# A change to a kernel

A Trainium2 kernel in Tile. Each change is traced through the code before it is run; then its result is given, and at the end why.

## The kernel

This version passes the check below.

~~~python
from contextlib import ExitStack
import concourse.bass as bass
import concourse.tile as tile
from concourse import mybir
from concourse.masks import make_identity
from concourse._compat import with_exitstack
FP = mybir.dt.float32
AF = mybir.ActivationFunctionType
ALU = mybir.AluOpType
AX = mybir.AxisListType
PSUM = bass.MemoryType.PSUM
DRAM = bass.MemoryType.DRAM
@with_exitstack
def kernel_body(
    ctx: ExitStack,
    tc: tile.TileContext,
    x: bass.AP,
    norm_scale: bass.AP,
    in_w: bass.AP,
    in_b: bass.AP,
    conv_w: bass.AP,
    conv_b: bass.AP,
    xproj_w: bass.AP,
    dt_w: bass.AP,
    dt_b: bass.AP,
    A_log: bass.AP,
    D: bass.AP,
    out_w: bass.AP,
    out_b: bass.AP,
    W_uv: bass.AP,
    b_uv: bass.AP,
    gamma: bass.AP,
    beta: bass.AP,
    W_out: bass.AP,
    b_out: bass.AP,
    router_w: bass.AP,
    w_gate: bass.AP,
    w_up: bass.AP,
    w_down: bass.AP,
    out: bass.AP,
):
    nc = tc.nc
    P = 128
    B, T, H = x.shape
    I = out_w.shape[0]
    N = A_log.shape[1]
    R = dt_w.shape[0]
    K = conv_w.shape[0]
    E, _, F = w_gate.shape
    NI = I // P
    GB = 2
    G = GB * T
    NG = B // GB
    NT = G // P
    NC = 4
    XW = R + 2 * N
    FC = [(f, min(P, F - f)) for f in range(0, F, P)]
    NF = len(FC)
    EW = 2 * F + NF * H
    TOP = 2
    NB = (TOP * G - E) // P + E
    SE = W_out.shape[0]
    NE = SE // P
    LN_EPS = 1e-5
    RMS_EPS = 1e-6
    const = ctx.enter_context(tc.tile_pool(name="const", bufs=1))
    resid = ctx.enter_context(tc.tile_pool(name="resid", bufs=NG))
    norm = ctx.enter_context(tc.tile_pool(name="norm", bufs=2))
    mam = ctx.enter_context(tc.tile_pool(name="mam", bufs=1))
    scan = ctx.enter_context(tc.tile_pool(name="scan", bufs=2))
    ffn = ctx.enter_context(tc.tile_pool(name="ffn", bufs=2))
    small = ctx.enter_context(tc.tile_pool(name="small", bufs=3))
    att = ctx.enter_context(tc.tile_pool(name="att", bufs=1))
    dram = ctx.enter_context(tc.tile_pool(name="dram", bufs=2, space=DRAM))
    ps_mm = ctx.enter_context(tc.tile_pool(name="ps_mm", bufs=2, space=PSUM))
    ps_y = ctx.enter_context(tc.tile_pool(name="ps_y", bufs=1, space=PSUM))
    ps_gu = ctx.enter_context(tc.tile_pool(name="ps_gu", bufs=3, space=PSUM))
    ps_dn = ctx.enter_context(tc.tile_pool(name="ps_dn", bufs=1, space=PSUM))
    hbm = ctx.enter_context(tc.tile_pool(name="hbm", bufs=1, space=DRAM))
    def load_x(g):
        t = resid.tile([P, NT, H], FP, tag="x", name=f"x_{g}")
        nc.sync.dma_start(
            t, x[g * GB : (g + 1) * GB].rearrange("b (c p) h -> p (b c) h", p=P)
        )
        return t
    xs = [load_x(0)]
    rows = {}
    vecs = const.tile([32, P], FP, name="vecs")
    nc.vector.memset(vecs, 0.0)
    nrow = 0
    for name, src in (
        ("norm_scale", norm_scale.rearrange("(c p) -> c p", p=P)),
        ("in_b", in_b.rearrange("(c p) -> c p", p=P)),
        ("conv_w", conv_w.rearrange("k (c p) -> (k c) p", p=P)),
        ("conv_b", conv_b.rearrange("(c p) -> c p", p=P)),
        ("dt_b", dt_b.rearrange("(c p) -> c p", p=P)),
        ("D", D.rearrange("(c p) -> c p", p=P)),
        ("b_uv", b_uv.rearrange("(c p) -> c p", p=P)),
        ("gamma", gamma),
        ("beta", beta),
    ):
        n = src.shape[0]
        nc.scalar.dma_start(vecs[nrow : nrow + n, :], src)
        rows[name] = nrow
        nrow += n
    in_w_sb = const.tile([P, in_w.shape[1]], FP, name="in_w_sb")
    nc.sync.dma_start(in_w_sb, in_w)
    xproj_sb = const.tile([P, NI, XW], FP, name="xproj_sb")
    nc.scalar.dma_start(xproj_sb, xproj_w.rearrange("(c p) w -> p c w", p=P))
    dt_w_sb = const.tile([R, I], FP, name="dt_w_sb")
    nc.scalar.dma_start(dt_w_sb, dt_w)
    a_sb = const.tile([P, NI, N], FP, name="a_sb")
    nc.sync.dma_start(a_sb, A_log.rearrange("(c p) n -> p c n", p=P))
    out_w_sb = const.tile([P, NI, H], FP, name="out_w_sb")
    nc.sync.dma_start(out_w_sb, out_w.rearrange("(c p) h -> p c h", p=P))
    out_b_row = const.tile([1, H], FP, name="out_b_row")
    nc.sync.dma_start(out_b_row, out_b.rearrange("(o h) -> o h", o=1))
    xs += [load_x(g) for g in range(1, NG)]
    router_sb = const.tile([P, E], FP, name="router_sb")
    nc.gpsimd.dma_start(router_sb, router_w)
    we_sb = const.tile([P, E, EW], FP, name="we_sb")
    for h0 in range(0, E, E // 2):
        es = slice(h0, h0 + E // 2)
        nc.gpsimd.dma_start(we_sb[:, es, 0:F], w_gate[es].rearrange("e h f -> h e f"))
        nc.gpsimd.dma_start(we_sb[:, es, F : 2 * F], w_up[es].rearrange("e h f -> h e f"))
        for j, (f0, fn) in enumerate(FC):
            d0 = 2 * F + j * H
            nc.gpsimd.dma_start(
                we_sb[:fn, es, d0 : d0 + H],
                w_down[es, f0 : f0 + fn, :].rearrange("e f h -> f e h"),
            )
    we_flat = we_sb.rearrange("p e w -> p (e w)")
    wuv_sb = const.tile([P, W_uv.shape[1]], FP, name="wuv_sb")
    nc.gpsimd.dma_start(wuv_sb, W_uv)
    wout_sb = const.tile([P, NE, H], FP, name="wout_sb")
    nc.gpsimd.dma_start(wout_sb, W_out.rearrange("(c p) h -> p c h", p=P))
    b_v_row = const.tile([1, SE], FP, name="b_v_row")
    nc.gpsimd.dma_start(
        b_v_row, b_uv[SE : 2 * SE].rearrange("(o h) -> o h", o=1)
    )
    b_out_row = const.tile([1, H], FP, name="b_out_row")
    nc.gpsimd.dma_start(b_out_row, b_out.rearrange("(o h) -> o h", o=1))
    ident = const.tile([P, P], FP, name="ident")
    make_identity(nc, ident)
    ones_row = const.tile([1, P], FP, name="ones_row")
    nc.vector.memset(ones_row, 1.0)
    ln_eps = const.tile([P, 1], FP, name="ln_eps")
    nc.vector.memset(ln_eps, LN_EPS)
    rms_eps = const.tile([P, 1], FP, name="rms_eps")
    nc.vector.memset(rms_eps, RMS_EPS)
    zero = const.tile([P, 1], FP, name="zero")
    nc.vector.memset(zero, 0.0)
    rank = const.tile([P, NT, E], FP, name="rank")
    for e in range(E):
        nc.vector.memset(rank[:, :, e : e + 1], float(E - e))
    upper = const.tile([P, P], FP, name="upper")
    nc.gpsimd.memset(upper, 1.0)
    nc.gpsimd.affine_select(
        upper, upper, pattern=[[1, P]], compare_op=ALU.is_gt, fill=0.0,
        base=0, channel_multiplier=-1,
    )
    ones = const.tile([P, P], FP, name="ones")
    nc.vector.memset(ones, 1.0)
    again = const.tile([P, E, NT], FP, name="again")
    nc.vector.memset(again, 1.0)
    nc.vector.memset(again[:, :, 0:1], 0.0)
    full = const.tile([P, NT], FP, name="full")
    for k in range(NT):
        nc.vector.memset(full[:, k : k + 1], float(k * P))
    block_i = const.tile([1, NB], mybir.dt.int32, name="block_i")
    nc.gpsimd.iota(block_i, pattern=[[1, NB]], base=0, channel_multiplier=0)
    block_no = const.tile([1, NB], FP, name="block_no")
    nc.vector.tensor_copy(block_no, block_i)
    slots_in = [hbm.tile([NB * P, H], FP, name=f"slots_in{i}") for i in range(2)]
    slots_out = [hbm.tile([NB * P, H], FP, name=f"slots_out{i}") for i in range(2)]
    blank = const.tile([P, H], FP, name="blank")
    nc.gpsimd.memset(blank, 0.0)
    for d in slots_in:
        nc.sync.dma_start(
            d.rearrange("(b p) h -> p b h", p=P), blank.unsqueeze(1).to_broadcast([P, NB, H])
        )
    inner = [const.tile([P, NF * P], FP, name=f"inner{i}") for i in range(3)]
    for t in inner:
        nc.gpsimd.memset(t[:, F:], 0.0)
    cols_ps = ps_mm.tile([P, 512], FP, tag="mm", name="cols_ps")
    nc.tensor.transpose(cols_ps[:, :32], vecs, ident[:32, :32])
    cols = const.tile([P, 32], FP, name="cols")
    nc.vector.tensor_copy(cols, cols_ps[:, :32])
    def col(name, i=0):
        r = rows[name] + i
        return cols[:, r : r + 1]
    q_gb = const.tile([P, 2], FP, name="q_gb")
    nc.vector.tensor_scalar_mul(q_gb[:, 0:1], col("gamma", 0), 1.0 / T)
    nc.vector.tensor_scalar_mul(q_gb[:, 1:2], col("beta", 0), 1.0 / T)
    nc.scalar.activation(a_sb, a_sb, AF.Exp, bias=zero)
    nc.vector.tensor_scalar_mul(a_sb, a_sb, -1.0)
    def layernorm(xg, name):
        st = small.tile([P, NT, nc.vector.BN_STATS_DIM], FP, tag="st", name=f"st_{name}")
        mv = small.tile([P, NT, nc.vector.BN_AGGR_DIM], FP, tag="mv", name=f"mv_{name}")
        for t in range(NT):
            nc.vector.bn_stats(st[:, t, :], xg[:, t, :])
            nc.vector.bn_aggr(mv[:, t, :], st[:, t, :])
        rstd = small.tile([P, NT], FP, tag="rstd", name=f"rstd_{name}")
        nc.scalar.activation(rstd, mv[:, :, 1], AF.Sqrt, bias=ln_eps)
        nc.vector.reciprocal(rstd, rstd)
        xn = norm.tile([P, NT, H], FP, tag="xn", name=f"xn_{name}")
        for t in range(NT):
            nc.vector.tensor_scalar(
                xn[:, t, :], xg[:, t, :], mv[:, t, 0:1], rstd[:, t : t + 1],
                ALU.subtract, ALU.mult,
            )
        return xn
    def transposed(xn, name, scale=None):
        ps = ps_mm.tile([P, NT, P], FP, tag="mm", name=f"tp_{name}")
        for t in range(NT):
            nc.tensor.transpose(ps[:, t, :], xn[:, t, :], ident)
        xT = norm.tile([P, G], FP, tag="xT", name=f"xT_{name}")
        flat = ps.rearrange("p t q -> p (t q)")
        if scale is None:
            nc.scalar.copy(xT, flat)
        else:
            nc.scalar.mul(xT, flat, scale)
        return xT
    def project_back(xg, srcT, w_sb, bias_row, name):
        ps = ps_mm.tile([P, NT, H], FP, tag="mm", name=f"pb_{name}")
        for t in range(NT):
            nc.tensor.matmul(ps[:, t, :], lhsT=ones_row, rhs=bias_row, start=True, stop=False)
            for c in range(len(srcT)):
                nc.tensor.matmul(
                    ps[:, t, :], lhsT=srcT[c][:, t * P : (t + 1) * P], rhs=w_sb[:, c, :],
                    start=False, stop=(c == len(srcT) - 1),
                )
        nc.vector.tensor_add(xg, xg, ps)
    def mamba(g):
        xg = xs[g]
        xn = layernorm(xg, f"m{g}")
        ss = small.tile([P, NT], FP, tag="ss", name=f"ss_{g}")
        sq = mam.tile([P, H], FP, tag="rsq", name=f"rsq_{g}")
        for t in range(NT):
            nc.scalar.activation(
                sq, xn[:, t, :], AF.Square, accum_out=ss[:, t : t + 1]
            )
        rr = small.tile([P, NT], FP, tag="rr", name=f"rr_{g}")
        nc.scalar.activation(rr, ss, AF.Sqrt, bias=rms_eps, scale=1.0 / H)
        nc.vector.reciprocal(rr, rr)
        for t in range(NT):
            nc.vector.tensor_scalar_mul(xn[:, t, :], xn[:, t, :], rr[:, t : t + 1])
        xT = transposed(xn, f"m{g}", scale=col("norm_scale"))
        yield
        h = []
        for c in range(NI):
            ps = ps_mm.tile([P, G], FP, tag="mm", name=f"hid_{g}_{c}")
            nc.tensor.matmul(ps, lhsT=in_w_sb[:, c * P : (c + 1) * P], rhs=xT, start=True, stop=True)
            hp = mam.tile([P, GB, K - 1 + T], FP, tag="hp", name=f"hp_{g}_{c}")
            nc.gpsimd.memset(hp[:, :, 0 : K - 1], 0.0)
            nc.scalar.activation(
                hp[:, :, K - 1 :], ps.rearrange("p (b t) -> p b t", b=GB),
                AF.Identity, bias=col("in_b", c),
            )
            cv = mam.tile([P, GB, T], FP, tag="cv", name=f"cv_{g}_{c}")
            nc.vector.tensor_scalar_mul(cv, hp[:, :, 0:T], col("conv_w", c))
            for k in range(1, K):
                nc.vector.scalar_tensor_tensor(
                    cv, hp[:, :, k : k + T], col("conv_w", k * NI + c), cv,
                    ALU.mult, ALU.add,
                )
            hc = mam.tile([P, G], FP, tag=f"h{c}", name=f"h_{g}_{c}")
            nc.scalar.activation(
                hc, cv.rearrange("p b t -> p (b t)"), AF.Silu, bias=col("conv_b", c)
            )
            h.append(hc)
            yield
        gate = []
        for c in range(NI):
            ps = ps_mm.tile([P, G], FP, tag="mm", name=f"gat_{g}_{c}")
            w0 = I + c * P
            nc.tensor.matmul(ps, lhsT=in_w_sb[:, w0 : w0 + P], rhs=xT, start=True, stop=True)
            gc = mam.tile([P, G], FP, tag=f"g{c}", name=f"g_{g}_{c}")
            nc.scalar.activation(gc, ps, AF.Silu, bias=col("in_b", NI + c))
            gate.append(gc)
        ps = ps_mm.tile([P, G], FP, tag="mm", name=f"xpj_{g}")
        for c in range(NI):
            nc.tensor.matmul(ps[:XW, :], lhsT=xproj_sb[:, c, :], rhs=h[c], start=(c == 0), stop=(c == NI - 1))
        xpj = mam.tile([XW, G], FP, tag="xpj", name=f"xpj_sb_{g}")
        nc.vector.tensor_copy(xpj, ps[:XW, :])
        bc = dram.tile([2 * N, G], FP, tag="bc", name=f"bc_{g}")
        nc.sync.dma_start(bc, xpj[R:XW, :])
        yield
        delta, du = [], []
        for c in range(NI):
            ps = ps_mm.tile([P, G], FP, tag="mm", name=f"dt_{g}_{c}")
            nc.tensor.matmul(ps, lhsT=dt_w_sb[:, c * P : (c + 1) * P], rhs=xpj[:R, :], start=True, stop=True)
            dl = mam.tile([P, G], FP, tag=f"dl{c}", name=f"dl_{g}_{c}")
            ex = mam.tile([P, G], FP, tag="ex", name=f"ex_{g}_{c}")
            ww = mam.tile([P, G], FP, tag="ww", name=f"ww_{g}_{c}")
            nc.scalar.activation(ex, ps, AF.Abs, bias=col("dt_b", c))
            nc.vector.tensor_scalar(dl, ps, col("dt_b", c), 0.0, ALU.add, ALU.max)
            nc.scalar.activation(ex, ex, AF.Exp, bias=zero, scale=-1.0)
            nc.vector.tensor_scalar_add(ww, ex, 1.0)
            nc.vector.scalar_tensor_tensor(ex, ww, 1.0, ex, ALU.subtract, ALU.subtract)
            nc.scalar.activation(ww, ww, AF.Ln, bias=zero)
            nc.vector.tensor_sub(ww, ww, ex)
            nc.vector.tensor_add(dl, dl, ww)
            dc = mam.tile([P, G], FP, tag=f"du{c}", name=f"du_{g}_{c}")
            nc.vector.tensor_mul(dc, dl, h[c])
            delta.append(dl)
            du.append(dc)
            yield
        ys = [ps_y.tile([P, G], FP, tag=f"y{c}", name=f"y_{g}_{c}") for c in range(NI)]
        for q in range(N // NC):
            bt = scan.tile([P, NC, G], FP, tag="bt", name=f"bt_{g}_{q}")
            ct = scan.tile([P, NC, G], FP, tag="ct", name=f"ct_{g}_{q}")
            n0 = q * NC
            nc.sync.dma_start(bt, bc[n0 : n0 + NC, :].partition_broadcast(P))
            nc.sync.dma_start(ct, bc[N + n0 : N + n0 + NC, :].partition_broadcast(P))
            for c in range(NI):
                da = scan.tile([P, NC, G], FP, tag="da", name=f"da_{g}_{q}_{c}")
                for n in range(NC):
                    nc.scalar.activation(
                        da[:, n, :], delta[c], AF.Exp, bias=zero,
                        scale=a_sb[:, c, n0 + n : n0 + n + 1],
                    )
                st = scan.tile([P, NC, G], FP, tag="st", name=f"st_{g}_{q}_{c}")
                nc.vector.tensor_mul(
                    st, bt, du[c].unsqueeze(1).to_broadcast([P, NC, G])
                )
                for n in range(NC):
                    for b in range(GB):
                        s = slice(b * T, (b + 1) * T)
                        nc.vector.tensor_tensor_scan(
                            st[:, n, s], da[:, n, s], st[:, n, s], 0.0, ALU.mult, ALU.add
                        )
                nc.vector.tensor_mul(st, st, ct)
                for n in range(NC):
                    nc.tensor.matmul(
                        ys[c], lhsT=ident, rhs=st[:, n, :],
                        start=(n0 + n == 0), stop=(n0 + n == N - 1),
                    )
                yield
        for c in range(NI):
            nc.vector.scalar_tensor_tensor(du[c], h[c], col("D", c), ys[c], ALU.mult, ALU.add)
            nc.vector.tensor_mul(du[c], du[c], gate[c])
        project_back(xg, du, out_w_sb, out_b_row, f"m{g}")
        yield
    turn = [0]
    def moe(g, which):
        nm = f"{which}{g}"
        xg = xs[g]
        xn = layernorm(xg, nm)
        xT = transposed(xn, nm)
        lg = ps_mm.tile([P, NT, E], FP, tag="mm", name=f"lg_{nm}")
        for t in range(NT):
            nc.tensor.matmul(
                lg[:, t, :], lhsT=xT[:, t * P : (t + 1) * P], rhs=router_sb,
                start=True, stop=True,
            )
        def stile(tag, wide=True):
            shape = [P, NT, E] if wide else [P, NT]
            return small.tile(shape, FP, tag=tag, name=f"{tag}_{nm}")
        def wide(t):
            return t.unsqueeze(2).to_broadcast([P, NT, E])
        pr = stile("pr")
        mx = stile("mx", False)
        nc.vector.tensor_reduce(mx, lg, AX.X, ALU.max)
        nc.vector.tensor_tensor(pr, lg, wide(mx), ALU.subtract)
        nc.scalar.activation(pr, pr, AF.Exp, bias=zero)
        nc.vector.tensor_reduce(mx, pr, AX.X, ALU.add)
        nc.vector.reciprocal(mx, mx)
        nc.vector.tensor_mul(pr, pr, wide(mx))
        def pick(p, oh, tag):
            top = stile(f"top{tag}", False)
            first = stile("first", False)
            nc.vector.tensor_reduce(top, p, AX.X, ALU.max)
            nc.vector.tensor_tensor(oh, p, wide(top), ALU.is_equal)
            nc.vector.tensor_mul(oh, oh, rank)
            nc.vector.tensor_reduce(first, oh, AX.X, ALU.max)
            nc.vector.tensor_tensor(oh, oh, wide(first), ALU.is_equal)
            return top
        oh = small.tile([P, TOP, NT, E], FP, tag="oh", name=f"oh_{nm}")
        top1 = pick(pr, oh[:, 0], "1")
        nc.vector.scalar_tensor_tensor(pr, oh[:, 0], -4.0, pr, ALU.mult, ALU.add)
        top2 = pick(pr, oh[:, 1], "2")
        nc.vector.tensor_add(mx, top1, top2)
        nc.vector.reciprocal(mx, mx)
        nc.vector.tensor_mul(top1, top1, mx)
        nc.vector.tensor_mul(top2, top2, mx)
        yield
        mask = small.tile([P, E, NT], FP, tag="mask", name=f"mask_{nm}")
        nc.vector.tensor_add(mask.rearrange("p e t -> p t e"), oh[:, 0], oh[:, 1])
        runs = small.tile([P, E, NT], FP, tag="runs", name=f"runs_{nm}")
        flat = "p e t -> p (e t)"
        nc.vector.tensor_tensor_scan(
            runs.rearrange(flat), again.rearrange(flat), mask.rearrange(flat), 0.0, ALU.mult, ALU.add
        )
        earlier = small.tile([P, E, NT], FP, tag="earlier", name=f"earlier_{nm}")
        nc.vector.tensor_sub(earlier, runs, mask)
        pos = ps_mm.tile([P, E * NT + E], FP, tag="mm", name=f"pos_{nm}")
        nc.tensor.matmul(pos[:, 0 : E * NT], lhsT=upper, rhs=mask.rearrange(flat), start=True, stop=False)
        nc.tensor.matmul(pos[:, 0 : E * NT], lhsT=ones, rhs=earlier.rearrange(flat), start=False, stop=True)
        nc.tensor.matmul(pos[:, E * NT :], lhsT=ones, rhs=runs[:, :, NT - 1], start=True, stop=True)
        more = small.tile([P, E, NT], FP, tag="more", name=f"more_{nm}")
        nc.vector.tensor_tensor(
            more, pos[:, E * NT :].unsqueeze(2).to_broadcast([P, E, NT]),
            full.unsqueeze(1).to_broadcast([P, E, NT]), ALU.is_gt,
        )
        nblk = small.tile([P, E], FP, tag="nblk", name=f"nblk_{nm}")
        nc.vector.tensor_reduce(nblk, more, AX.X, ALU.add)
        ends = small.tile([P, E], FP, tag="ends", name=f"ends_{nm}")
        nc.vector.tensor_tensor_scan(ends, ones[:, 0:E], nblk, 0.0, ALU.mult, ALU.add)
        nc.vector.tensor_sub(nblk, ends, nblk)
        place = small.tile([P, E, NT], FP, tag="place", name=f"place_{nm}")
        nc.vector.scalar_tensor_tensor(
            place, nblk.unsqueeze(2).to_broadcast([P, E, NT]), float(P),
            pos[:, 0 : E * NT].rearrange("p (e t) -> p e t", e=E), ALU.mult, ALU.add,
        )
        for k in range(TOP):
            nc.vector.tensor_mul(oh[:, k], oh[:, k], place.rearrange("p e t -> p t e"))
        slot = small.tile([P, TOP, NT], mybir.dt.int32, tag="slot", name=f"slot_{nm}")
        slot_f = small.tile([P, TOP, NT], FP, tag="slot_f", name=f"slot_f_{nm}")
        nc.vector.tensor_reduce(slot_f, oh, AX.X, ALU.add)
        nc.vector.tensor_copy(slot, slot_f)
        past = small.tile([1, NB, E], FP, tag="past", name=f"past_{nm}")
        nc.vector.tensor_tensor(
            past, block_no.unsqueeze(2).to_broadcast([1, NB, E]),
            ends[0:1, :].unsqueeze(1).to_broadcast([1, NB, E]), ALU.is_ge,
        )
        owner = small.tile([1, NB], FP, tag="owner", name=f"owner_{nm}")
        nc.vector.tensor_reduce(owner, past, AX.X, ALU.add)
        where = small.tile([1, NB], mybir.dt.int32, tag="where", name=f"where_{nm}")
        nc.vector.tensor_scalar(where, owner, float(E - 1), float(EW), ALU.min, ALU.mult)
        di, do = slots_in[turn[0] % 2], slots_out[turn[0] % 2]
        turn[0] += 1
        sent = []
        for t in range(NT):
            for k in range(TOP):
                i = nc.gpsimd.indirect_dma_start(
                    out=di, out_offset=bass.IndirectOffsetOnAxis(ap=slot[:, k, t : t + 1], axis=0),
                    in_=xn[:, t, :], in_offset=None,
                )
                for s in sent:
                    tc.declare_no_dep(i.ins, s, reason="slots differ")
                sent.append(i.ins)
        yield
        xb = ffn.tile([P, NB, H], FP, tag="xb", name=f"xb_{nm}", bufs=1)
        nc.sync.dma_start(xb, di.rearrange("(b p) h -> p b h", p=P))
        BT = 4
        xbT = {}
        def turn_blocks(b0):
            n = min(BT, NB - b0)
            ps = ps_mm.tile([P, BT, P], FP, tag="mm", name=f"xbp_{nm}_{b0}")
            for i in range(n):
                nc.tensor.transpose(ps[:, i, :], xb[:, b0 + i, :], ident)
            t = ffn.tile([P, BT, P], FP, tag="xbT", name=f"xbT_{nm}_{b0}")
            nc.scalar.copy(t[:, 0:n, :], ps[:, 0:n, :])
            for i in range(n):
                xbT[b0 + i] = t[:, i, :]
        dn = {}
        def down(b, at, it):
            tp = ps_gu.tile([P, NF, P], FP, tag="gu", name=f"itp_{nm}_{b}")
            for j in range(NF):
                nc.tensor.transpose(tp[:, j, :], it[:, j * P : (j + 1) * P], ident)
            itT = ffn.tile([P, NF, P], FP, tag="itT", name=f"itT_{nm}_{b}")
            nc.scalar.copy(itT, tp)
            if b % BT == 0:
                dn[b // BT] = ps_dn.tile([P, BT, H], FP, tag="dn", name=f"dn_{nm}_{b}")
            ps = dn[b // BT]
            for j, (f0, fn) in enumerate(FC):
                nc.tensor.matmul(
                    ps[:, b % BT, :], lhsT=itT[:fn, j, :],
                    rhs=we_flat[:fn, bass.ds(at + 2 * F + j * H, H)],
                    start=(j == 0), stop=(j == NF - 1),
                )
            if b % BT == BT - 1 or b == NB - 1:
                b0, n = b - b % BT, b % BT + 1
                yb = ffn.tile([P, BT, H], FP, tag="yb", name=f"yb_{nm}_{b}")
                nc.vector.tensor_copy(yb[:, 0:n, :], ps[:, 0:n, :])
                nc.sync.dma_start(
                    do[b0 * P : (b + 1) * P, :].rearrange("(b p) h -> p b h", p=P),
                    yb[:, 0:n, :],
                )
        before = None
        for b in range(NB):
            if b % BT == 0:
                turn_blocks(b)
            at = nc.tensor.value_load(where[0:1, b : b + 1], min_val=0, max_val=(E - 1) * EW)
            gp = ps_gu.tile([P, F], FP, tag="gu", name=f"gp_{nm}_{b}")
            nc.tensor.matmul(gp, lhsT=xbT[b], rhs=we_flat[:, bass.ds(at, F)], start=True, stop=True)
            sg = ffn.tile([P, F], FP, tag="sg", name=f"sg_{nm}_{b}")
            nc.scalar.activation(sg, gp, AF.Silu, bias=zero)
            up = ps_gu.tile([P, F], FP, tag="gu", name=f"up_{nm}_{b}")
            nc.tensor.matmul(up, lhsT=xbT[b], rhs=we_flat[:, bass.ds(at + F, F)], start=True, stop=True)
            it = inner[b % len(inner)]
            nc.vector.tensor_mul(it[:, 0:F], up, sg)
            if before is not None:
                down(*before)
            before = (b, at, it)
            if b % 2:
                yield
        down(*before)
        yield
        for t in range(NT):
            for k, top in enumerate((top1, top2)):
                yk = ffn.tile([P, H], FP, tag=f"yk{k}", name=f"yk_{nm}_{t}_{k}")
                nc.gpsimd.indirect_dma_start(
                    out=yk, out_offset=None, in_=do,
                    in_offset=bass.IndirectOffsetOnAxis(ap=slot[:, k, t : t + 1], axis=0),
                )
                nc.vector.scalar_tensor_tensor(
                    xg[:, t, :], yk, top[:, t : t + 1], xg[:, t, :], ALU.mult, ALU.add
                )
        yield
    def attention(g):
        xg = xs[g]
        xT = transposed(layernorm(xg, f"a{g}"), f"a{g}")
        uT = []
        for c in range(NE):
            ps = ps_gu.tile([P, G], FP, tag="gu", name=f"u_{g}_{c}")
            nc.tensor.matmul(ps, lhsT=wuv_sb[:, c * P : (c + 1) * P], rhs=xT, start=True, stop=True)
            u = att.tile([P, G], FP, tag=f"u{c}", name=f"uT_{g}_{c}")
            nc.scalar.activation(u, ps, AF.Silu, bias=col("b_uv", c))
            uT.append(u)
        ps = ps_gu.tile([P, G], FP, tag="gu", name=f"base_{g}")
        nc.tensor.matmul(ps, lhsT=wuv_sb[:, 2 * SE : 2 * SE + P], rhs=xT, start=True, stop=True)
        base = att.tile([P, G], FP, tag="base", name=f"baseT_{g}")
        nc.scalar.activation(base, ps, AF.Silu, bias=col("b_uv", 2 * NE))
        qT = att.tile([P, G], FP, tag="q", name=f"qT_{g}")
        nc.vector.tensor_scalar(qT, base, q_gb[:, 0:1], q_gb[:, 1:2], ALU.mult, ALU.add)
        kT = att.tile([P, G], FP, tag="k", name=f"kT_{g}")
        nc.vector.tensor_scalar(kT, base, col("gamma", 1), col("beta", 1), ALU.mult, ALU.add)
        v = att.tile([P, NT, SE], FP, tag="v", name=f"v_{g}")
        for t0 in range(0, NT, 2):
            ps = ps_gu.tile([P, 2, SE], FP, tag="gu", name=f"v_{g}_{t0}")
            for i in range(2):
                t = t0 + i
                nc.tensor.matmul(ps[:, i, :], lhsT=ones_row, rhs=b_v_row, start=True, stop=False)
                nc.tensor.matmul(
                    ps[:, i, :], lhsT=xT[:, t * P : (t + 1) * P], rhs=wuv_sb[:, SE : 2 * SE],
                    start=False, stop=True,
                )
            nc.scalar.activation(v[:, t0 : t0 + 2, :], ps, AF.Silu, bias=zero)
        yield
        MC = T // P
        for b in range(GB):
            s = slice(b * T, (b + 1) * T)
            ps = ps_gu.tile([P, MC, T], FP, tag="gu", name=f"sc_{g}_{b}")
            for m in range(MC):
                k0 = b * T + m * P
                nc.tensor.matmul(ps[:, m, :], lhsT=kT[:, k0 : k0 + P], rhs=qT[:, s], start=True, stop=True)
            sq = att.tile([P, MC, T], FP, tag="sq", name=f"sq_{g}_{b}")
            nc.scalar.activation(sq, ps, AF.Relu, bias=zero)
            nc.vector.tensor_mul(sq, sq, sq)
            ps = ps_gu.tile([P, NE, T], FP, tag="gu", name=f"av_{g}_{b}")
            for c in range(NE):
                for m in range(MC):
                    nc.tensor.matmul(
                        ps[:, c, :], lhsT=v[:, b * MC + m, c * P : (c + 1) * P], rhs=sq[:, m, :],
                        start=(m == 0), stop=(m == MC - 1),
                    )
            for c in range(NE):
                nc.vector.tensor_mul(uT[c][:, s], uT[c][:, s], ps[:, c, :])
            yield
        project_back(xg, uT, wout_sb, b_out_row, f"a{g}")
        yield
    def rest(g):
        yield from moe(g, "p")
        yield from attention(g)
        yield from moe(g, "r")
        nc.sync.dma_start(
            out[g * GB : (g + 1) * GB].rearrange("b (c p) h -> p (b c) h", p=P), xs[g]
        )
        yield
    for _ in mamba(0):
        pass
    for g in range(NG):
        ahead = mamba(g + 1) if g + 1 < NG else None
        for i, _ in enumerate(rest(g)):
            if ahead is not None and i % 4 != 3:
                next(ahead, None)
        if ahead is not None:
            for _ in ahead:
                pass
_INS = [
    'L0_attn_a_x', 'L0_attn_a_norm_scale', 'L0_attn_a_in_w', 'L0_attn_a_in_b',
    'L0_attn_a_conv_w', 'L0_attn_a_conv_b', 'L0_attn_a_xproj_w', 'L0_attn_a_dt_w',
    'L0_attn_a_dt_b', 'L0_attn_a_A_log', 'L0_attn_a_D', 'L0_attn_a_out_w',
    'L0_attn_a_out_b', 'L0_attn_b_W_uv', 'L0_attn_b_b_uv', 'L0_attn_b_gamma',
    'L0_attn_b_beta', 'L0_attn_b_W_out', 'L0_attn_b_b_out', 'L0_ffn_router_w',
    'L0_ffn_w_gate', 'L0_ffn_w_up', 'L0_ffn_w_down',
]
_OUTS = [((8, 256, 128), 'float32')]
def kernel(**inputs):
    import numpy as _np
    import concourse.bacc as _bacc
    import concourse.tile as _tile
    from concourse import mybir as _mybir
    from concourse.bass_utils import run_bass_kernel_spmd as _run
    nc = _bacc.Bacc("TRN2", target_bir_lowering=False, num_devices=1)
    arrays, args = {}, []
    for name in _INS:
        a = _np.ascontiguousarray(inputs[name])
        arrays[f"in_{name}_dram"] = a
        args.append(nc.dram_tensor(f"in_{name}_dram", a.shape, _mybir.dt.from_np(a.dtype), kind="ExternalInput").ap())
    for i, (shape, dtype) in enumerate(_OUTS):
        dt = _mybir.dt.from_np(_np.dtype(dtype))
        args.append(nc.dram_tensor(f"out_{i}_dram", shape, dt, kind="ExternalOutput").ap())
    with _tile.TileContext(nc) as tc:
        kernel_body(tc, *args)
    r = _run(nc, [arrays], core_ids=[0])
    got = tuple(r.results[0][f"out_{i}_dram"] for i in range(len(_OUTS)))
    return got[0]
~~~

## The check

Each version is built for the chip and then run in the instruction-level simulator with its race detector on. The run must end, and the outputs must be finite and agree with the reference within bounds. A version can fail by a data race, a semaphore race, a deadlock, NaN or inf, wrong values, a read of memory that it has not written, or a refusal by the build. The simulator fills memory that was never written with NaN and refuses most reads of bytes that still belong to an earlier tile. Tile gives a tile its slot at its first write; tiles of one tag take their slots in the order in which the code first writes them, while other ready work may be reordered; a deadlock over slots is found when the kernel is built.

## Change 1, to the kernel above

~~~diff
--- before.py
+++ after.py
@@ -343,6 +343,9 @@
         project_back(xg, du, out_w_sb, out_b_row, f"m{g}")
         yield
     turn = [0]
+    STEPS_MOE = 6 + NB // 2
+    STEPS_SSM = 2 + NI + 1 + NI + NI * N // NC
+    STOP = object()
     def moe(g, which):
         nm = f"{which}{g}"
         xg = xs[g]
@@ -561,24 +564,29 @@
             yield
         project_back(xg, uT, wout_sb, b_out_row, f"a{g}")
         yield
-    def rest(g):
+    def first(g):
         yield from moe(g, "p")
         yield from attention(g)
+    def second(g):
         yield from moe(g, "r")
         nc.sync.dma_start(
             out[g * GB : (g + 1) * GB].rearrange("b (c p) h -> p (b c) h", p=P), xs[g]
         )
         yield
-    for _ in mamba(0):
-        pass
-    for g in range(NG):
-        ahead = mamba(g + 1) if g + 1 < NG else None
-        for i, _ in enumerate(rest(g)):
-            if ahead is not None and i % 4 != 3:
-                next(ahead, None)
-        if ahead is not None:
-            for _ in ahead:
-                pass
+    for r in range(NG + 2):
+        lanes = []
+        if r >= 2:
+            lanes.append([second(r - 2), STEPS_MOE + 1])
+        if 1 <= r <= NG:
+            lanes.append([first(r - 1), STEPS_MOE + 2 + GB])
+        if r < NG:
+            lanes.append([mamba(r), STEPS_SSM])
+        done = [0] * len(lanes)
+        while any(l[0] for l in lanes):
+            i = min((d / l[1], i) for i, (l, d) in enumerate(zip(lanes, done)) if l[0])[1]
+            done[i] += 1
+            if next(lanes[i][0], STOP) is STOP:
+                lanes[i][0] = None
 _INS = [
     'L0_attn_a_x', 'L0_attn_a_norm_scale', 'L0_attn_a_in_w', 'L0_attn_a_in_b',
     'L0_attn_a_conv_w', 'L0_attn_a_conv_b', 'L0_attn_a_xproj_w', 'L0_attn_a_dt_w',
~~~

### Trace

1. The diff, in order.
 - Hunk 1 adds the integers `STEPS_MOE` and `STEPS_SSM` and a sentinel `STOP`. No memory is touched.
 - Hunk 2 splits `rest(g)` into `first(g)` (moe "p", attention) and `second(g)` (moe "r", the output DMA). The bodies are unchanged.
 - Hunk 2 also replaces the two-way driver with rounds `r` in `range(NG + 2)`, interleaving up to three generators: `second(r - 2)`, `first(r - 1)`, `mamba(r)`. Two moe generators can now be open at once. They share tags `xn`, `xT` (pool `norm`, bufs=2), `mm` (2 banks), `gu` (3), `dn` (1), `xb` (bufs=1), `itT` (2), the `small` tags (3), `inner[0..2]`, and `slots_in`/`slots_out`.

2. Sizes. The output shape gives B=8, T=256, H=128, so GB=2, G=512, NT=4, NG=4. E is not printed as a number; `NB = (TOP * G - E) // P + E` gives 15 if E=8 and 9 if E=2. Rounds run r=0..5. Round 0 is `mamba(0)` alone; round 1 is `first(0)` and `mamba(1)`; rounds 2 and 3 have three lanes; round 4 has `second(2)` and `first(3)`; round 5 has `second(3)` alone.

3. Order of groups. Does each group pass mamba, first and second in sequence? `mamba(g)` ends in round g, `first(g)` runs in round g+1, `second(g)` in g+2, and `while any(l[0] for l in lanes)` drains every round. The update of `xs[g]` therefore keeps its order. `resid` has bufs=NG, so all four residual tiles stay alive. This closes.

4. Step selection. `min((d / l[1], i) ...)` takes the lowest fraction, ties to the lowest lane. In round 2 all three fractions start at 0, so the first three calls are s1 (second(0)), f1 (first(1)), m1 (mamba(2)). Only then does any lane take its second step. An underestimate of steps alters only the pacing; a finished lane is set to `None`. The loop in Python ends.

5. Round 1, tag `xn`. f1 calls `xn = layernorm(xg, nm)` and m1 calls `layernorm(xg, f"m{g}")`: two tiles in two slots. The mamba one is read by `transposed` in the same step. The moe one is read up to `in_=xn[:, t, :]` in its second step. The next `xn` is attention's, after that send. Nothing here needs a third slot at once, so round 1 can proceed.

6. Round 2, tag `xn`: who frees a slot for m1? Three tiles are first written in the order xn_r0 (s1), xn_p1 (f1), xn_m2 (m1), with `norm` at bufs=2.
 - xn_r0 is last read by `nc.gpsimd.indirect_dma_start(out=di, ..., in_=xn[:, t, :], ...)`, which stands after the first `yield` of `moe`, so in s2.
 - xn_p1 is last read by the same line in f2.
 - xn_m2 therefore waits until the sends of s2 or f2 have completed.

7. Could s2 run ahead of the stalled m1, since ready work may be reordered? Its send needs `slot`, which comes from `slot_f`, from `place`, from `pos`. The line is `pos = ps_mm.tile([P, E * NT + E], FP, tag="mm", ...)`. Tag `mm` in code order is tp_r0, lg_r0, tp_p1, lg_p1, tp_m2, and only then pos from s2 (and later pos from f2).
 tp_m2 is first written by `nc.tensor.transpose(ps[:, t, :], xn[:, t, :], ident)`, which reads xn_m2. Since tiles of one tag are first written in code order, pos_r0 cannot be written before tp_m2.
 The chain is: xn_m2 waits for the send of xn_r0 or xn_p1; each send waits for its pos; each pos waits behind tp_m2; tp_m2 waits for xn_m2. The cycle closes whatever the lane speeds are and for any E.

8. A second place: `xb` with bufs=1. In round 2 both moes load `xb` at their third step. The step fractions, with N=STEPS_MOE, are f3 at 2/(N+4) and s3 at 2/(N+1), so f3 comes first. xb_p1 is read by `turn_blocks` up to the last multiple of 4 below NB, which is 12 for NB=15 and 8 for NB=9, several steps later. xb_r0 in s3 waits for that release.
 The transposes of s3 into an `mm` tile read xb_r0, and the later `turn_blocks(4)` of first(1) needs an `mm` tile after it in code order. That is another cycle, independent of step 7.

9. A third place: `dn`, bufs=1. A `dn` tile is open over four blocks. s3's `down(0)` wants the bank before first(1) has run `down(3)`. The tag `itT` (2 slots) then fills with second's blocks before first's block 3 gets one. This again points to a circular wait.

10. Values: is `inner` private to a moe? `it = inner[b % len(inner)]` is one set of three for all generators. After f3 (b=0, 1) the pending `before` holds inner[1]. s3 then writes inner[0] and inner[1] through `nc.vector.tensor_mul(it[:, 0:F], up, sg)`. f4's `down(1, ...)` would read second's product from inner[1]. The overwrite is in code order, so dependency tracking would preserve it: wrong values, if the kernel ran at all.

11. DRAM slots. `turn[0] % 2` gives s2 and f2 different `slots_in`/`slots_out` pairs, and each round's two moes alternate. `declare_no_dep` covers only sends of one moe, whose rows differ. No fault appears there.

12. Weighing. Step 7 is met first and holds on every schedule that keeps the order of first writes: in round 2 the three `xn` tiles exceed two slots, and the tile that would free one sits behind the blocked `mm` tile. Steps 8 and 9 are further circular waits over slots. The corrupted `inner` of step 10 would need a kernel that gets built. The forecast is a deadlock over slots, found at build.

Verdict before the run: it deadlocks (chance of passing: 2 in 100).

### Result

The version deadlocked.

~~~text
DeadlockException: Deadlock detected!
Tile hp_2_1_1811 (needed by I-1812, InstMemset from kernel.py::255) is waiting for a slot of tag 'hp' of pool 'mam' (bufs=1); all of that tag's slots are held by hp_2_0_1693.
Tile xn_m2_1611 (needed by I-1612, InstTensorScalarPtr from kernel.py::208) is waiting for a slot of tag 'xn' of pool 'norm' (bufs=2); all of that tag's slots are held by xn_p1_1553, xn_r0_1495.
If the tiles on a line above must be live at the same time, raise bufs= for their tag or give some of them another tag.
  line 614, in kernel: with _tile.TileContext(nc) as tc:
~~~

## Trying a fix

Steps 6 and 7 found it: xn_m2_1611 waits while xn_p1_1553 and xn_r0_1495 hold both slots of tag xn (bufs=2). Tile hp_2_1_1811, behind hp_2_0_1693 in the same mamba(2), follows from that stall. Steps 8, 9 and 10 name xb, dn and inner, mended too.

~~~diff
--- before.py
+++ after.py
@@ -75,6 +75,6 @@
     ps_mm = ctx.enter_context(tc.tile_pool(name="ps_mm", bufs=2, space=PSUM))
     ps_y = ctx.enter_context(tc.tile_pool(name="ps_y", bufs=1, space=PSUM))
-    ps_gu = ctx.enter_context(tc.tile_pool(name="ps_gu", bufs=3, space=PSUM))
-    ps_dn = ctx.enter_context(tc.tile_pool(name="ps_dn", bufs=1, space=PSUM))
+    ps_gu = ctx.enter_context(tc.tile_pool(name="ps_gu", bufs=2, space=PSUM))
+    ps_dn = ctx.enter_context(tc.tile_pool(name="ps_dn", bufs=2, space=PSUM))
     hbm = ctx.enter_context(tc.tile_pool(name="hbm", bufs=1, space=DRAM))
     def load_x(g):
@@ -180,5 +180,5 @@
             d.rearrange("(b p) h -> p b h", p=P), blank.unsqueeze(1).to_broadcast([P, NB, H])
         )
-    inner = [const.tile([P, NF * P], FP, name=f"inner{i}") for i in range(3)]
+    inner = [const.tile([P, NF * P], FP, name=f"inner{i}") for i in range(4)]
     for t in inner:
         nc.gpsimd.memset(t[:, F:], 0.0)
@@ -204,5 +204,5 @@
         nc.scalar.activation(rstd, mv[:, :, 1], AF.Sqrt, bias=ln_eps)
         nc.vector.reciprocal(rstd, rstd)
-        xn = norm.tile([P, NT, H], FP, tag="xn", name=f"xn_{name}")
+        xn = norm.tile([P, NT, H], FP, tag="xn", name=f"xn_{name}", bufs=3)
         for t in range(NT):
             nc.vector.tensor_scalar(
@@ -445,13 +445,16 @@
                 sent.append(i.ins)
         yield
-        xb = ffn.tile([P, NB, H], FP, tag="xb", name=f"xb_{nm}", bufs=1)
-        nc.sync.dma_start(xb, di.rearrange("(b p) h -> p b h", p=P))
         BT = 4
         xbT = {}
         def turn_blocks(b0):
             n = min(BT, NB - b0)
+            xb = ffn.tile([P, BT, H], FP, tag="xb", name=f"xb_{nm}_{b0}")
+            nc.sync.dma_start(
+                xb[:, 0:n, :],
+                di[b0 * P : (b0 + n) * P, :].rearrange("(b p) h -> p b h", p=P),
+            )
             ps = ps_mm.tile([P, BT, P], FP, tag="mm", name=f"xbp_{nm}_{b0}")
             for i in range(n):
-                nc.tensor.transpose(ps[:, i, :], xb[:, b0 + i, :], ident)
+                nc.tensor.transpose(ps[:, i, :], xb[:, i, :], ident)
             t = ffn.tile([P, BT, P], FP, tag="xbT", name=f"xbT_{nm}_{b0}")
             nc.scalar.copy(t[:, 0:n, :], ps[:, 0:n, :])
@@ -493,5 +496,5 @@
             up = ps_gu.tile([P, F], FP, tag="gu", name=f"up_{nm}_{b}")
             nc.tensor.matmul(up, lhsT=xbT[b], rhs=we_flat[:, bass.ds(at + F, F)], start=True, stop=True)
-            it = inner[b % len(inner)]
+            it = inner[(2 if which == "r" else 0) + b % 2]
             nc.vector.tensor_mul(it[:, 0:F], up, sg)
             if before is not None:
~~~

In code order xn now peaks at three live tiles with three slots, dn and xbT at two with two; xb and every mm or gu tile dies within its step, so code order always can proceed. Each moe lane owns two inner tiles. PSUM stays at its old bank total. SBUF gains one xn and one inner tile, while xb shrinks to two four-block tiles. Remaining risks are the SBUF total and more TensorE registers held by value_load across lanes. Chance of passing: 87 in 100.

The patched version passed the check.

The build and the simulator accept the version with all three lanes, and the patched version was not run on a chip. The patch cures the fault. It gives up some room for overlap: `gu` has two banks instead of three, each moe lane has two `inner` tiles, and `xb` is loaded in groups of four blocks. No run tested the `xb`, `dn` and `inner` hunks alone, so their separate need is not proven.

## Why change 1 failed

A tile gets a slot at its first write, and tiles of one tag are first written in code order. In straight code such as this kernel's, if, at each first write in that order, fewer earlier tiles of the tag are still to be used than it has slots, the instructions can always proceed in code order, and no circular wait over slots arises. Before the change, one lane of moe or attention ran beside one of mamba, so two `xn` slots were enough, and a single `xb`, `dn` and `inner` set served the one open moe.

On a chip. The build stops while the instructions are being ordered, so no program exists and nothing reaches a chip.

The trace in hindsight. The decision fell in steps 6 and 7. The message shows the wait on `xn`; it does not name `mm`, and that link comes from the code.

Step 7 is false in "only then pos from s2 (and later pos from f2)": after one step each, f stands at 1/(N+4) and s at 1/(N+1), so f2 writes its `pos` first. Both still follow tp_m2, so the cycle stands.

Steps 8, 9 and 10 name further faults, which no run showed alone. The patched version has none of them: `xb` is a four-block tile with two slots, used up within a step; `dn` has a bank for each open moe; and each moe lane has its own `inner` tiles. The values of E in step 2 were assumed, and the cycle of step 7 does not rest on them.

To carry over. When a driver goes from two interleaved generators to three, count for each shared tag, at each first write in code order, how many earlier tiles are still to be used; a count at the yields alone misses a tile such as `xn_m2`, which is written and last read within one step. Where the count reaches the number of slots, check whether the read that frees a slot stands behind a blocked tile of another tag in code order.
